# A change to a kernel

A Trainium2 kernel in raw Bass. Each change is traced through the code before it is run; then its result is given, and at the end why.

## The inputs

From the reference program:

~~~python
kernel_name = 'mk_xattn_ffn_d2_seqx_r8_4cc5ed'
~~~

The reference program's inputs, by name, type and shape:

~~~text
x: float32 [32, 128, 128]
ctx_1024: float32 [32, 128, 128]
mask_BxSxS2_ik1: int32 [32, 128, 128]
L0_xattn_Wq: float32 [128, 128]
L0_xattn_Wk: float32 [128, 128]
L0_xattn_Wv: float32 [128, 128]
L0_xattn_Wo: float32 [128, 128]
L0_ffn_W1: float32 [512, 128]
L0_ffn_b1: float32 [512]
L0_ffn_W2: float32 [128, 512]
L0_ffn_b2: float32 [128]
L1_xattn_Wq: float32 [128, 128]
L1_xattn_bq: float32 [128]
L1_xattn_Wk: float32 [32, 128]
L1_xattn_bk: float32 [32]
L1_xattn_Wv: float32 [32, 128]
L1_xattn_bv: float32 [32]
L1_xattn_Wo: float32 [128, 128]
L1_xattn_bo: float32 [128]
L1_xattn_ln_g: float32 [128]
L1_xattn_ln_b: float32 [128]
L1_ffn_wg_red: float32 [16, 128]
L1_ffn_wg: float32 [8, 16]
L1_ffn_w1: float32 [8, 128, 512]
L1_ffn_b1: float32 [8, 512]
L1_ffn_w2: float32 [8, 512, 128]
L1_ffn_b2: float32 [8, 128]
~~~

## The kernel

This version passes the check below. Parts that the changes do not touch are left out, as marked.

~~~python
from contextlib import ExitStack
from functools import partial
import numpy as np
import concourse.bass as bass
from concourse import mybir
ALU = mybir.AluOpType
ACT = mybir.ActivationFunctionType
AX = mybir.AxisListType
F32 = mybir.dt.float32
BF16 = mybir.dt.bfloat16
F16 = mybir.dt.float16
I32 = mybir.dt.int32
B, S, D = 32, 128, 128
HEADS, DK = 16, 8
KV1 = 4
FF = 512
FC = FF // 128
EXPERTS, GATE = 8, 16
QUARTERS = 4
HQ = HEADS // QUARTERS
PAIR = 2 * S
PAIRS = B // 2
BODY = 6
AHEAD = 8
START = -4
EARLY = 8
# ... lines 27 to 31 left out
ONES = float(np.uint32(0x3F803F80).view(np.float32))
STRIDE = 8
MAXROW = SLOTS
TILE = 64
VW = DK + 1
VCOL = 32
# ... lines 38 to 41 left out
SCALE = float(1.0 / np.sqrt(np.float32(DK)))
MASKED = -float(2.0 ** 100)
LN_EPS = 1e-5
RW = 2 * D + 4
SCORE_AT, TOKEN_AT = 2 * D, 2 * D + 1
TOKENS = B * S
BLOCKS = B + EXPERTS - 1
# ... lines 49 to 63 stand in the diff
BIG_ROUND = 12582912.0
def build(nc, a, out):
    ctx = ExitStack()
    with ctx:
        def sb(name, shape, dt=F32):
            return ctx.enter_context(nc.sbuf_tensor(name, shape, dt))
        sems = {}
        def sem(name):
            if name not in sems:
                sems[name] = ctx.enter_context(nc.semaphore(name))
            return sems[name]
        def count(value):
            return max(value, 0) if isinstance(value, int) else value
        SCORE = ctx.enter_context(nc.psum_tensor("score", [128, 2, 512], F32))
        SCORET = ctx.enter_context(nc.psum_tensor("scoreT", [128, 2, 512], F32))
        bank = [SCORE[:, 0, :], SCORE[:, 1, :], SCORET[:, 0, :], SCORET[:, 1, :]]
        bank += [ctx.enter_context(nc.psum_tensor(f"bank{i}", [128, 512], F32)) for i in range(4, 8)]
        PVOUT = bank[4]
        MAXT = bank[7][:, 264:328].bitcast(BF16)
        XNT, VAL = bank[5][:, 0:PAIR], bank[5][:, PAIR:PAIR + D + KV]
        HEADED = bank[4][:, PAIR:PAIR + HEADS * HALF]
# ... lines 85 to 90 stand in the diff
        XR = sb("XR", [128, B, RW])
        X = XR[:, :, D:2 * D]
        LX = XR[:, :, D - EXPERTS:2 * D]
        LOGITS = XR[:, :, D - EXPERTS:D]
        MASK = XR[:].bitcast(BF16)[:, :, 0:S]
# ... lines 96 to 102 stand in the diff
        sinT = sb("sinT", [128, 128])
        W0 = sb("W0", [128, 5, 128])
# ... lines 105 to 117 left out
        F1b = sb("F1b", [128, FC])
        F2 = sb("F2", [128, FC, 128])
# ... lines 120 to 122 left out
        M2 = sb("M2", [128, EXPERTS, FC, 128])
# ... lines 124 to 142 left out
        KVT = sb("KVT", [128, 2, B, KV // 2])
# ... lines 144 to 166 left out
        hT = sb("hT", [128, 2, FC, PAIR])
        qred = sb("qred", [128, 2])
        qgam = sb("qgam", [128, 2])
        We = [sb(f"We{i}", [128, FF + FC + D])[:] for i in range(TURNS)]
        W1e, b1e, b2e = [w[:, 0:FF] for w in We], [w[:, FF:FF + FC] for w in We], [w[:, FF + FC:] for w in We]
        bhT = [P32[:, QUARTERS - 1 + i, :] for i in range(TURNS)]
        XA = [sb(f"XA{i}", [128, D])[:] for i in range(TURNS)]
        XB = [sb(f"XB{i}", [128, RW - D])[:] for i in range(TURNS)]
        bxT = [sb(f"bxT{i}", [128, 128])[:] for i in range(TURNS)]
        by = [sb(f"by{i}", [128, D + 1])[:] for i in range(TURNS)]
# ... lines 177 to 179 left out
        mstats = sb("mstats", [128, B, 6])
        mmv = sb("mmv", [128, B, 2])
# ... lines 182 to 188 stand in the diff
        product = sb("product", [128, MOST, EXPERTS])
        chosen = sb("chosen", [128, MOST, EXPERTS], F16)
        both = sb("both", [128, EXPERTS], F16)
        sums = sb("sums", [128, EXPERTS], F16)
# ... lines 193 to 204 stand in the diff
        early_place = sb("early_place", [1, 3, EARLY_BLOCKS])
# ... lines 206 to 212 stand in the diff
        before = sb("before", [128, 128], F16)
        onesh = sb("onesh", [128, 128], F16)
        rows_d = nc.dram_tensor("expert_rows", [(EXPERTS + 1) * REGION, RW], F32, kind="Internal").ap()
# ... lines 216 to 241 left out
        FIRST_LOADED, LOADED, EXPERTS_LOADED = 16 * len(first_loads), 16 * (len(other_loads) + len(late_loads)), 16 * (len(expert_loads) + PAIRS)
# ... lines 243 to 270 left out
        def body_loop(eng, step, first=-AHEAD, before=None, end=B + 3, nb=NB):
# ... lines 272 to 283 left out
        def body_steps(step, first, end, before=None):
            for t in range(first, end):
                if before and t in before:
                    before[t]()
                run(step, t)
# ... lines 289 to 311 left out
        def every_block(step, first, end):
            for j in range(first, end):
                step(j, j % TURNS, j // TURNS + 1)
        block = ctx.enter_context(nc.Block())
        @block.sync
        def _(sp):
# ... lines 318 to 323 left out
            def attention(L):
# ... lines 325 to 334 left out
                def load_adj(k):
                    p = pair(k)
                    if is_pair(p):
                        row = known(p * 2)
                        sp.dma_start(adj[:, bass.ds(row, 2), :], maskd[:, bass.ds(row, 2), :]).then_inc(sem("adj_loaded"), 16)
                def load_down(k):
                    p = pair(k)
                    if is_pair(p):
                        row = known(p + 0)
                        sp.dma_start(downs[:, bass.ds(row, 1), :, :], downs_d[:, bass.ds(row, 1), :, :]).then_inc(sem("experts_loaded"), 16)
# ... lines 345 to 411 left out
                sp.dma_start(dst, src).then_inc(sem("experts_loaded"), 16)
            sp.wait_ge(sem("zeros_set"), 1)
            sp.dma_start(rows_d[0:DUMMIES * 128, 0:2 * D].rearrange("(n p) w -> p n w", p=128),
                         zero.unsqueeze(1).broadcast_to([128, DUMMIES, 2 * D])).then_inc(sem("rows_blank"), 16)
            sp.dma_start(rows_d[0:DUMMIES * 128, 2 * D:RW], a["tails"][0:DUMMIES * 128]).then_inc(sem("rows_blank"), 16)
            sp.dma_start(blank[:, :, 2 * D:RW], a["tails"][DUMMIES * 128:].rearrange("(e p) w -> p e w", p=128)
                         ).then_inc(sem("tails_loaded"), 16)
# ... lines 419 to 426 left out
            sp.wait_ge(sem("pv_done"), 2 * B)
# ... lines 428 to 432 left out
            body_loop(sp, attention(1))
            def first_row(j):
# ... lines 435 to 447 stand in the diff
                sp.wait_ge(sem("b_transposed"), count(j - TURNS + 1))
                sp.dma_start(XA[r], rows_d[bass.ds(row, 128), 0:D]).then_inc(sem(f"xa_loaded{r}"), 16)
# ... lines 450 to 467 stand in the diff
            def quantize_sums():
                pe.wait_ge(sem("weights_loaded"), LOADED)
                pe.wait_ge(sem("abs_summed"), 2)
                nc.tensor.matmul(SUMS, ones[:], qred[:], start=True, stop=True).then_inc(sem("abs_total"), 1)
            def attention(L, folds={}, between={}):
# ... lines 473 to 476 left out
                WQ, WO = (W0[:, 0, :], W0[:, 4, :]) if L == 0 else (W1Q[:], W1X[:])
                def xn_transposes(k, t):
                    p = pair(k)
                    if is_pair(p):
# ... lines 481 to 487 left out
                        for b in range(2):
                            mm = nc.tensor.transpose(XNT[:, b * S:(b + 1) * S], xn[:, b, :], eye[:])
                        mm.then_inc(sem("xn_transposed"), 1)
                def project_q(k, half):
                    p = pair(k)
                    if is_pair(p) and half <= 1 - L:
# ... lines 494 to 501 left out
                        mm = nc.tensor.matmul(QK[:, half * PAIR:(half + 1) * PAIR], W0[:, 1, :] if half else WQ, xnT[:],
# ... lines 503 to 505 left out
                def base_logits(k, i):
                    p = pair(k)
                    if is_pair(p):
# ... lines 509 to 513 left out
                        mm = nc.tensor.matmul(BASE[:, i * EXPERTS:(i + 1) * EXPERTS], xnT[:, i * S:(i + 1) * S], Wc[:],
# ... lines 515 to 517 left out
                def project_k(k, half):
                    p, b = pair(k), turn(k)
                    if is_pair(p):
# ... lines 521 to 525 left out
                        mm = nc.tensor.matmul(at[:, half * PAIR:(half + 1) * PAIR], W0[:, 2 + half, :], ctxT[b][:],
# ... lines 527 to 584 left out
                    pe.wait_ge(sem("exp_done"), count(2 * (t + T0) + half))
# ... lines 586 to 616 left out
                    pe.wait_ge(sem("exp_done"), 2 * (t + T0) + half + 1)
# ... lines 618 to 625 left out
                    mm.then_inc(sem("pv_done"), 1)
# ... lines 627 to 717 left out
            def ffn(early, between):
                def transposes(p, b):
                    if is_pair(p):
# ... lines 721 to 724 left out
                        for h in range(2):
                            mm = nc.tensor.transpose(f_turned(p, b)[:, h * S:(h + 1) * S], fxn[:, b, h, :], eye[:])
                        mm.then_inc(sem("f_transposed"), 1)
                def up(p, b):
                    if is_pair(p):
                        pe.wait_ge(sem("f_xnT_ready"), p + 1)
                        for c in range(FC):
                            if c % 2 == 0:
                                pe.wait_ge(sem("f_relu"), count(FC * (p - 1) + c + 2))
                            mm = nc.tensor.matmul(f_hidden(p, c), F1[:, c * 128:(c + 1) * 128],
# ... lines 735 to 737 left out
                def down(p, b):
                    pe.wait_ge(sem("f_relu"), FC * (p + 1))
                    for h in range(2):
                        pe.wait_ge(sem("f_added"), count(2 * p + h - 1))
                        for c in range(FC):
                            mm = nc.tensor.matmul(f_result(p, h), hT[:, b, c, h * S:(h + 1) * S], F2[:, c, :],
# ... lines 744 to 761 left out
                def turn_keys():
# ... lines 763 to 765 left out
                    for g in range(GROUPS1):
                        mm = nc.tensor.transpose(bank[5 + g // 4][:, g % 4 * 128:(g % 4 + 1) * 128],
# ... lines 768 to 780 left out
                def first_down():
                    pe.wait_ge(sem("exp_done"), 2 * B)
# ... lines 783 to 789 left out
                between[-2] = partial(down, PAIRS - 2, 0)
                between[-1] = partial(down, PAIRS - 1, 1)
# ... lines 792 to 799 stand in the diff
            def early_turn(j):
                pe.wait_ge(sem(f"xa_loaded{j}"), 16)
                pe.wait_ge(sem("b_xT_ready"), j)
# ... lines 803 to 845 stand in the diff
                        for c in range(FC):
# ... lines 847 to 853 stand in the diff
                        for c in range(FC):
                            mm = nc.tensor.matmul(bank[4 + r][:, 0:D], bhT[r][:, c * 128:(c + 1) * 128],
# ... lines 856 to 866 stand in the diff
            def gate_through():
                pe.wait_ge(sem("gate_unitT"), 1)
                nc.tensor.matmul(FOLD[:, 0:EXPERTS], WGR[:], wgT[:], start=True, stop=True).then_inc(sem("gate_joined"), 1)
            def gate_sums():
                pe.wait_ge(sem("gate_plain"), 1)
                nc.tensor.matmul(FOLD[:, 0:EXPERTS], ones[:], Wcp[:], start=True, stop=True).then_inc(sem("gate_total"), 1)
# ... lines 873 to 880 left out
            def column_sums():
                nc.tensor.matmul(FOLD, ones[:], W1G[:], start=True, stop=True).then_inc(sem("ln_summed"), 1)
            step = attention(0, {B - 8: quantize_sums, B - 6: gate_turn, B - 5: gate_through, B - 4: gate_sums,
                                 B - 3: gate_of_output, B - 2: bias_through, B - 1: column_sums})
            for t in range(-AHEAD, START):
                run(step, t)
            between = {}
            early = attention(1, between=between)
# ... lines 889 to 896 stand in the diff
            act.wait_ge(sem("ones_set"), 1)
            nc.scalar.activation(warm[:, 0:1], ones[:, 0:1], ACT.Exp).then_inc(sem("warm"), 1)
            def attention(L):
# ... lines 900 to 908 left out
                def whole(k, which):
# ... lines 910 to 926 left out
                        act.wait_ge(sem("pv_done"), count(2 * t - 10))
                        nc.scalar.copy(Vc[:, k % BODY, :].rearrange("p (h e) -> p h e", e=VCOL)[:, :, 0:DK],
                                       VAL[:, 0:D].rearrange("p (h d) -> p h d", d=DK)).then_inc(sem("v_ready"), 1)
                def keys_and_values(t):
                    if is_batch(t):
                        row = KVT[:, :, t, :] if isinstance(t, int) else KVT[:, :, bass.ds(t, 1), :].rearrange("p x o n -> p x (o n)")
# ... lines 933 to 937 left out
                        act.wait_ge(sem("pv_done"), count(2 * (t + T0) + half - 2))
# ... lines 939 to 941 left out
                        nc.scalar.activation(P32[:, at:at + 2, :], SCORET[:], ACT.Exp, scale=SCALE).then_inc(sem("exp_done"), 1)
                def evac_outs(t):
                    if is_batch(t):
                        act.wait_ge(sem("pv_done"), 2 * (t + T0) + 2)
# ... lines 946 to 994 left out
                def normals_at(t):
# ... lines 996 to 998 left out
                    for lo, end in UNITS[:3]:
                        first = lo + 2 * (t - end - 6)
# ... lines 1001 to 1039 left out
            def ffn(early):
# ... lines 1041 to 1045 left out
                def relus(p, b):
                    if is_pair(p):
                        for c in range(FC):
                            act.wait_ge(sem("f_up"), 2 * p + c // 2 + 1)
                            act.wait_ge(sem("f_down"), count(2 * (p - 1)))
                            nc.scalar.activation(hT[:, b, c, :], f_hidden(p, c), ACT.Relu,
                                                 bias=F1b[:, c:c + 1]).then_inc(sem("f_relu"), 1)
# ... lines 1053 to 1060 left out
                def whole_keys(n):
                    act.wait_ge(sem("k1_turned"), n + 1)
                    act.wait_ge(sem("pv_done"), 2 * B)
                    nc.scalar.activation(k1full[:, n, :], bank[5 + n][:, :], ACT.Identity, bias=cols[:, 1:2]).then_inc(sem("k1_full"), 1)
# ... lines 1065 to 1072 left out
                    relus(0, 0)
                return {B - 2: first_evac, B: first_relus}, partial(every_pair, step)
# ... lines 1075 to 1109 stand in the diff
                if t == -AHEAD + 2:
                    act.wait_ge(sem("zeros_set"), 1)
                    nc.scalar.copy(Qs[2], blank[:].rearrange("p e w -> p (e w)")[:, 0:HEADS * S // 2].bitcast(BF16).rearrange("p (h s) -> p h s", s=PAIR)).then_inc(sem("stacks_cleared"), 1)
            early = attention(1)
# ... lines 1114 to 1125 stand in the diff
            nc.gpsimd.memset(powers[:, 0:4], -0.5).then_inc(sem("powers_set"), 1)
            nc.gpsimd.memset(powers[:, 4:5], 0.5).then_inc(sem("powers_set"), 1)
            nc.gpsimd.memset(powers[:, 5:9], LN_EPS).then_inc(sem("powers_set"), 1)
            nc.gpsimd.memset(blank[:], 0.0).then_inc(sem("zeros_set"), 1)
# ... lines 1130 to 1140 left out
            def x_shift(name, tiles, n, index):
                nc.gpsimd.tensor_tensor(xsd[:, tiles], xmv[:, tiles, 1], powers[:, 5:6].broadcast_to([128, n]), ALU.add
# ... lines 1143 to 1157 left out
            def attention(L):
# ... lines 1159 to 1161 left out
                def whole(k, which):
# ... lines 1163 to 1206 left out
                def own_values(k):
                    p, j = pair(k), k % BODY
                    if is_pair(p):
                        v = Vc[:, j:j + 2, 0:KV1 * VCOL].rearrange("p b (h e) -> p b h e", e=VCOL)[:, :, :, 0:DK]
                        bias = rowsb[:, 0, 0:KV1 * DK].rearrange("p (h d) -> p h d", d=DK).unsqueeze(1).broadcast_to([128, 2, KV1, DK])
                        pool.wait_ge(sem("kv_ready"), B)
                        pool.wait_ge(sem("pv_done"), max(2 * B, 4 * (p + P0) - 8))
# ... lines 1214 to 1273 left out
            early = attention(1)
# ... lines 1275 to 1316 left out
            body_steps(early, EARLY - AHEAD, LAST, {4: partial(x_scales, PAIRS - 1)})
            def step(j, r, turn):
                pool.wait_ge(sem("b_y_ready"), count(j + 1))
                pool.sem_inc(sem("going_out"), 1)
                at_ = by[r].bitcast(I32)[:, D:D + 1]
                nc.gpsimd.indirect_dma_start(out=out, out_offset=bass.IndirectOffsetOnAxis(ap=at_, axis=0),
                                             in_=by[r][:, 0:D], in_offset=None).then_inc(sem(f"gone_out{r}"), 16)
            every_block(step, 0, BLOCKS)
            for r in range(TURNS):
                pool.wait_ge(sem(f"gone_out{r}"), 16 * (BLOCKS // TURNS))
        @block.vector
        def _(dve):
            nc.vector.memset(ones[:], 1.0).then_inc(sem("ones_set"), 1)
            nc.vector.memset(XR[:, :, SCORE_AT:RW], 0.0).then_inc(sem("tails_cleared"), 1)
            nc.vector.memset(onesh[:], 1.0).then_inc(sem("ones_set"), 1)
            nc.vector.memset(first[:], 0.0).then_inc(sem("ones_set"), 1)
            nc.vector.memset(negp[:], 0.0).then_inc(sem("ones_set"), 1)
            heads = Vc[:].rearrange("p b (h e) -> p (b h) e", e=VCOL)
# ... lines 1335 to 1341 stand in the diff
                    nc.vector.bn_stats(st_[:, i, :], src(i)).then_inc(sem(name + "_stats"), 1)
                dve.wait_ge(sem(name + "_stats"), index * 2 * n + n)
# ... lines 1344 to 1346 left out
            def norm_apply(name, index, n, src, mv_, rs_, dst):
                dve.wait_ge(sem(name + "_rstd"), count(2 * (index + 1)))
                for i in range(n):
                    nc.vector.tensor_scalar(dst(i), src(i), mv_[:, i, 0:1], rs_[:, i:i + 1], ALU.subtract, ALU.mult
                                            ).then_inc(sem(name), 1)
            def attention(L, folds={}, gaps={}):
# ... lines 1353 to 1359 left out
                def rotate(k, which):
# ... lines 1361 to 1368 left out
                    for tab, dst, off in ((cosT, rotA, 0), (sinT, rotB, PAIR)):
                        ins = nc.vector.tensor_tensor(
# ... lines 1371 to 1486 left out
                        dve.wait_ge(sem("counted"), 1)
# ... lines 1488 to 1567 left out
            def ffn(early):
# ... lines 1569 to 1602 left out
                def cut_keys(n):
                    at = slice(n * 512, (n + 1) * 512)
                    dve.wait_ge(sem("k1_high"), n + 1)
                    for dst in (k1pieces[:, 1, at], k1rest[n]):
                        nc.vector.tensor_tensor(dst, k1full[:, n, :], k1pieces[:, 0, at], ALU.subtract).then_inc(sem("k1_pieces"), 1)
                def make_masks(lo, end):
                    dve.wait_ge(sem("adj_loaded"), 16 * PAIRS)
                    for t in range(lo, end, 2):
                        nc.vector.scalar_tensor_tensor(MASK[:, t:t + 2, :], adj[:, t:t + 2, :], 0.0,
                                                       upper[:].unsqueeze(1).broadcast_to([128, 2, 128]), ALU.is_equal, ALU.max
# ... lines 1613 to 1620 left out
                    every_pair(step)
                    dve.wait_ge(sem("f_added"), 2 * PAIRS)
# ... lines 1623 to 1629 stand in the diff
                dve.wait_ge(sem("regions_set"), 4)
                nc.vector.tensor_scalar(n, EARLY_COUNTS, -63.5, 1.0 / 128, ALU.add, ALU.mult).then_inc(sem("placing"), 1)
                dve.wait_ge(sem("placing"), 1)
                nc.vector.tensor_scalar(n, n, BIG_ROUND, None, ALU.add).then_inc(sem("placing"), 1)
                dve.wait_ge(sem("placing"), 2)
                nc.vector.scalar_tensor_tensor(n, n, BIG_ROUND, regions[:], ALU.subtract, ALU.subtract).then_inc(sem("placing"), 1)
                dve.wait_ge(sem("placing"), 3)
                nc.vector.tensor_tensor_scan(early_first[:, 0, 1:EXPERTS + 1], n, zero[:, 0:EXPERTS], 0.0, ALU.add, ALU.add).then_inc(sem("placing"), 1)
                dve.wait_ge(sem("placing"), 4)
                over = [1, EARLY_BLOCKS, EXPERTS]
                nc.vector.tensor_scalar(done[:], early_first[:, 0, 0:EXPERTS], -1.0, float(EARLY_BLOCKS), ALU.mult, ALU.add).then_inc(sem("placing"), 1)
                nc.vector.tensor_tensor(early_past[:, 0], blk[:, 0:EARLY_BLOCKS].unsqueeze(2).broadcast_to(over),
                                        f[:, 0, 1:EXPERTS + 1].unsqueeze(1).broadcast_to(over), ALU.is_ge).then_inc(sem("placing"), 1)
                nc.vector.scalar_tensor_tensor(f[:, 2, 0:EXPERTS], f[:, 0, 0:EXPERTS], -128.0, row_start[:, 0, :], ALU.mult, ALU.add
                                               ).then_inc(sem("placing"), 1)
                dve.wait_ge(sem("placing"), 5)
                nc.vector.scalar_tensor_tensor(done[:], done[:], 0.0, n, ALU.max, ALU.min).then_inc(sem("placing"), 1)
                dve.wait_ge(sem("placing"), 7)
                nc.vector.tensor_reduce(early_place[:, 0, :], early_past[:, 0], AX.X, ALU.add).then_inc(sem("placing"), 1)
                nc.vector.tensor_tensor(early_steps[:], f[:, 2, 1:EXPERTS + 1], f[:, 2, 0:EXPERTS], ALU.subtract).then_inc(sem("placing"), 1)
                dve.wait_ge(sem("placing"), 9)
                nc.vector.tensor_scalar(expert[:, 0:EARLY_BLOCKS], early_place[:, 0, :], float(EXPERTS - 1), None, ALU.min).then_inc(sem("placing"), 1)
                dve.wait_ge(sem("placing"), 10)
                nc.vector.tensor_tensor(early_past[:, 1], early_past[:, 0], early_steps[:].unsqueeze(1).broadcast_to(over), ALU.mult).then_inc(sem("placing"), 1)
                nc.vector.tensor_tensor(left[:], regions[:], done[:], ALU.add).then_inc(sem("placing"), 1)
                dve.wait_ge(sem("placing"), 12)
                nc.vector.tensor_reduce(early_place[:, 1, :], early_past[:, 1], AX.X, ALU.add).then_inc(sem("placing"), 1)
                nc.vector.scalar_tensor_tensor(row_start[:, 1, :], done[0:1, :], 128.0, row_start[:, 0, :], ALU.mult, ALU.add).then_inc(sem("placing"), 1)
                dve.wait_ge(sem("placing"), 14)
                nc.vector.scalar_tensor_tensor(early_place[:, 2, :], blk[:, 0:EARLY_BLOCKS], 128.0, early_place[:, 1, :], ALU.mult, ALU.add).then_inc(sem("placing"), 1)
                dve.wait_ge(sem("placing"), EARLY_PLACED)
                nc.vector.tensor_scalar(base[:, 0:EARLY_BLOCKS], early_place[:, 2, :], f[:, 2, 0:1], None, ALU.add).then_inc(sem("expert_ready"), 1)
            def early_pick(j):
                if j == 0:
                    dve.wait_ge(sem("expert_ready"), 1)
                    dve.wait_ge(sem("experts_loaded"), EXPERTS_LOADED)
                e = dve.value_load(expert[0:1, bass.ds(j, 1)], min_val=0, max_val=EXPERTS - 1)
                nc.vector.tensor_copy(We[j], ME[:, bass.ds(e, 1), :].rearrange("p o n -> p (o n)")).then_inc(sem("b_picked"), 1)
            def early_bias(j):
                dve.wait_ge(sem(f"xb_loaded{j}"), 16)
                nc.vector.tensor_copy(by[j].bitcast(I32)[:, D:D + 1], XB[j].bitcast(I32)[:, TOKEN_AT - D:TOKEN_AT - D + 1]).then_inc(sem("b_numbered"), 1)
# ... lines 1671 to 1723 stand in the diff
                def read_expert(j):
                    if j < BLOCKS:
# ... lines 1726 to 1734 stand in the diff
                                              ).then_inc(sem("b_numbered"), 1)
                        dve.wait_ge(sem("b_picked"), count(j + 1))
# ... lines 1737 to 1752 stand in the diff
                for t in range(lo, end):
# ... lines 1754 to 1825 left out
            def scale_norm():
# ... lines 1827 to 1829 left out
                nc.vector.tensor_scalar(W1G[:], W1X[:], cols[:, 2:3], None, ALU.mult).then_inc(sem("ln_scaled"), 1)
# ... lines 1831 to 1834 left out
            def fold_norm():
                dve.wait_ge(sem("ln_summed"), 2)
                nc.vector.scalar_tensor_tensor(W1X[:], FOLD, -1.0 / D, W1G[:], ALU.mult, ALU.add).then_inc(sem("ln_folded"), 1)
            def regions_set():
                nc.vector.tensor_scalar(regions[:], rank[:], float(REGION // 128), None, ALU.mult).then_inc(sem("regions_set"), 1)
                dve.sem_inc(sem("ranks_read"), 1)
                nc.vector.tensor_scalar(sums[:], rank[:], float(REGION // 128), None, ALU.mult).then_inc(sem("regions_set"), 1)
                nc.vector.memset(early_first[:], 0.0).then_inc(sem("regions_set"), 1)
                nc.vector.tensor_scalar(row_start[:, 0, :], rank[0:1, :], float(REGION), None, ALU.mult).then_inc(sem("regions_set"), 1)
            early = attention(1)
            begin, every = ffn(early)
            body_loop(dve, step, START, {-3: partial(x_group, 2), BODY - 1: sum_weights, B - 8: gate_square, B - 2: partial(begin, 2), B: partial(begin, 3),
# ... lines 1847 to 1854 stand in the diff
    inv = (1.0 / np.power(np.float32(10000.0), np.arange(0, DK, 2, dtype=np.float32) / np.float32(DK))).astype(np.float32)
    f = np.outer(np.arange(S, dtype=np.float32), inv).astype(np.float32)
# ... lines 1857 to 1922 left out
~~~

## The check

Each version is built for the chip and then run in the instruction-level simulator with its race detector on. The run must end, and the outputs must be finite and agree with the reference within bounds. A version can fail by a data race, a semaphore race, a deadlock, NaN or inf, wrong values, a read of memory that it has not written, or a refusal by the build. The simulator fills memory that was never written with NaN and refuses most reads of bytes that still belong to an earlier tile. The race detector takes semaphore waits and drains, with what follows from them, as order. Queue order serves between TensorE's matmuls and transposes, except in the row-tile case below; on another engine it does not order a compute instruction's write after an earlier compute instruction's read, whatever the distance. It also counts as data races, when nothing orders them, two engines on one PSUM bank and 32-partition quadrant, reads included; two matmuls from different row tiles of one tiling mode into one bank and quadrant; and two Pool instructions in which different Q7 cores both read or both write the same 16 partitions, the cores being counted from each operand's start partition. A wait on an engine's compute instruction covers its earlier compute instructions. Most reads of SBUF or PSUM bytes last written under another tensor's name are refused, padding included.

## Change 1, to the kernel above

~~~diff
--- before.py
+++ after.py
@@ -49,15 +49,17 @@
 DUMMIES = BLOCKS - B
 REGION = TOKENS + 128
 TURNS = 3
-WARM = 8
-EARLY_BLOCKS, EARLY_UNIT = 3, 2
+WARM = 12
+EARLY_BLOCKS, EARLY_UNIT = 9, 2
+WHOLE_BLOCKS = B - EXPERTS + 1
 SLOTS_OF_P = 3
 UNITS = ((0, 4), (4, 10), (10, 16), (16, 22), (22, 26), (26, 28), (28, 30), (30, 32))
 UNIT_AT = {end + 3: n for n, (_, end) in enumerate(UNITS)}
 SPREAD, HALF_SPREAD = 3, 4
 PICKED_AT = {at + (2 if n < SPREAD else 1 if n < HALF_SPREAD else 0): n for at, n in UNIT_AT.items()}
-EARLY_PLACED = 16
+EARLY_PLACED, BIASED = 16, 2
 EARLY_TILES = UNITS[EARLY_UNIT][1]
+BLANK_AT = 4
 LATER_BLOCKS = BLOCKS - EARLY_BLOCKS
 MOST = max(end - lo for lo, end in UNITS)
 LAST = B + 6
@@ -85,6 +87,7 @@
         QK = bank[6]
         OUTT, OUTP, OUTX = bank[7][:, 0:128], bank[7][:, 136:264], bank[6][:, 272:408]
         SUMS, FOLD = bank[7][:, 328:330], bank[7][:, 376:512]
+        COUNTS = bank[7][:, 136:136 + EXPERTS]
         EARLY_COUNTS = bank[5][:, PAIR:PAIR + EXPERTS]
         RANKS = bank[7][:, 376:376 + MOST * EXPERTS]
         BASE = bank[6][:, PAIR:PAIR + 2 * EXPERTS]
@@ -96,7 +99,7 @@
         eye = sb("eye", [128, 128])
         eyeb = sb("eyeb", [128, 128], BF16)
         ones = sb("ones", [128, 128])
-        warm = sb("warm", [128, 3])
+        warm = sb("warm", [128, 2])
         negI = sb("negI", [128, 128], BF16)
         upper = sb("upper", [128, 128], BF16)
         cosT = sb("cosT", [128, 128])
@@ -182,7 +185,7 @@
         mrstd = sb("mrstd", [128, B])
         mshift = sb("mshift", [128, B])
         spent = P32[:, 0:2, :].rearrange("p c n -> p (c n)")
-        past = spent[0:1, 0:2 * LATER_BLOCKS * EXPERTS].rearrange("p (i n e) -> p i n e", i=2, e=EXPERTS)
+        past = spent[0:1, 0:4 * LATER_BLOCKS * EXPERTS].rearrange("p (i n e) -> p i n e", i=2, e=2 * EXPERTS)
         lg = sb("lg", [128, MOST, EXPERTS])
         ex = sb("ex", [128, MOST, EXPERTS])
         cand = sb("cand", [128, MOST, EXPERTS])
@@ -193,12 +196,12 @@
         regions = sb("regions", [128, EXPERTS])
         top = sb("top", [128, 3, B])
         sloti = sb("sloti", [128, B], I32)
-        first = sb("first", [128, 3, EXPERTS + 1])
+        first = sb("first", [128, 3, 2 * EXPERTS + 1])
         blank = sb("blank", [128, EXPERTS, RW])
         zero = blank[:, 0, 0:2 * D]
         nothing = blank[:, 0, 0:PAIR // 2].bitcast(BF16)
         blk = sb("blk", [1, BLOCKS])
-        steps = sb("steps", [1, EXPERTS])
+        steps = sb("steps", [1, 2 * EXPERTS])
         place = sb("place", [1, 3, LATER_BLOCKS])
         early_first = sb("early_first", [128, 3, EXPERTS + 1])
         early_past = sb("early_past", [1, 2, EARLY_BLOCKS, EXPERTS])
@@ -206,7 +209,7 @@
         early_steps = sb("early_steps", [1, EXPERTS])
         done = sb("done", [128, EXPERTS])
         left = sb("left", [128, EXPERTS])
-        row_start = sb("row_start", [1, 2, EXPERTS])
+        row_start = sb("row_start", [1, 3, EXPERTS])
         base = sb("base", [1, BLOCKS], I32)
         ends = sb("ends", [1, EXPERTS], I32)
         expert = sb("expert", [1, BLOCKS], I32)
@@ -435,13 +438,14 @@
                 return sp.value_load(base[0:1, bass.ds(j, 1)], min_val=0, max_val=(EXPERTS + 1) * REGION - 128)
             sp.wait_ge(sem("expert_ready"), 1)
             sp.wait_ge(sem("scattered_first"), 16 * EARLY_TILES)
-            for j in range(EARLY_BLOCKS):
+            for j in range(TURNS):
                 row = first_row(j)
                 sp.dma_start(XA[j], rows_d[bass.ds(row, 128), 0:D]).then_inc(sem(f"xa_loaded{j}"), 16)
                 sp.dma_start(XB[j], rows_d[bass.ds(row, 128), D:RW]).then_inc(sem(f"xb_loaded{j}"), 16)
-            sp.wait_ge(sem("tails_loaded"), 16)
-            sp.wait_ge(sem("ends_ready"), 1)
-            for e in range(EXPERTS // 2):
+            def blank_end(e):
+                if e == 0:
+                    sp.wait_ge(sem("tails_loaded"), 16)
+                    sp.wait_ge(sem("ends_ready"), 1)
                 row = sp.value_load(ends[0:1, e:e + 1], min_val=0, max_val=(EXPERTS + 1) * REGION - 128)
                 sp.dma_start(rows_d[bass.ds(row, 128), :], blank[:, e, :]).then_inc(sem("rows_blank"), 16)
             def load_xn(j, r, row):
@@ -450,18 +454,21 @@
             def load_x(j, r, row):
                 sp.wait_ge(sem("b_y_ready"), count(j - TURNS + 1))
                 sp.dma_start(XB[r], rows_d[bass.ds(row, 128), D:RW]).then_inc(sem(f"xb_loaded{r}"), 16)
-            sp.wait_ge(sem("expert_ready"), 2)
-            rows = {r: first_row(EARLY_BLOCKS + r) for r in range(TURNS)}
-            sp.wait_ge(sem("rows_blank"), 16 * (2 + EXPERTS))
-            sp.wait_ge(sem("scattered"), 16 * (B - EARLY_TILES))
+            rows = {}
             def step(j, r, turn):
+                if j + TURNS == EARLY_BLOCKS:
+                    sp.wait_ge(sem("expert_ready"), 2)
+                    sp.wait_ge(sem("scattered"), 16 * (B - EARLY_TILES))
+                if j + TURNS == WHOLE_BLOCKS:
+                    sp.wait_ge(sem("rows_blank"), 16 * (2 + EXPERTS))
                 if j + TURNS < BLOCKS:
-                    if j >= EARLY_BLOCKS:
-                        rows[r] = first_row(j + TURNS)
+                    rows[r] = first_row(j + TURNS)
                     load_xn(j + TURNS, r, rows[r])
-                if EARLY_BLOCKS <= j + 1 < BLOCKS:
+                if TURNS <= j + 1 < BLOCKS:
                     load_x(j + 1, (r + 1) % TURNS, rows[(r + 1) % TURNS])
-            every_block(step, EARLY_BLOCKS - TURNS, BLOCKS)
+                if BLANK_AT <= j < BLANK_AT + 2 * EXPERTS and (j - BLANK_AT) % 2 == 0:
+                    blank_end((j - BLANK_AT) // 2)
+            every_block(step, 0, BLOCKS)
         @block.tensor
         def _(pe):
             pe.wait_ge(sem("first_loaded"), FIRST_LOADED)
@@ -792,8 +799,7 @@
                 return {B - 2: first_transposes, B - 1: first_up, B + 1: first_down}, rest
             def counts():
                 pe.wait_ge(sem("summed"), 2 * len(UNITS))
-                nc.tensor.matmul(bank[6][:, 0:EXPERTS], onesh[:], sums[:], start=True, stop=True
-                                 ).then_inc(sem("counted"), 1)
+                nc.tensor.matmul(COUNTS, onesh[:], sums[:], start=True, stop=True).then_inc(sem("counted"), 1)
             def early_counts():
                 pe.wait_ge(sem("summed"), 2 * (EARLY_UNIT + 1))
                 nc.tensor.matmul(EARLY_COUNTS, onesh[:], sums[:], start=True, stop=True).then_inc(sem("counted"), 1)
@@ -803,43 +809,29 @@
                 nc.tensor.transpose(bank[5][:, 0:128], XA[j], eye[:]).then_inc(sem("b_transposed"), 1)
             def early_up(j):
                 pe.wait_ge(sem("maxima"), 4 * B)
+                pe.wait_ge(sem("exp_done"), 4 * B)
                 pe.wait_ge(sem("b_xT_ready"), j + 1)
                 pe.wait_ge(sem("b_picked"), j + 1)
-                pe.wait_ge(sem("b_gelu"), count(j - 1))
                 for c in range(FC):
-                    mm = nc.tensor.matmul(bank[j % 2][:, c * 128:(c + 1) * 128], W1e[j][:, c * 128:(c + 1) * 128], bxT[j],
+                    mm = nc.tensor.matmul(bank[1 + j][:, c * 128:(c + 1) * 128], W1e[j][:, c * 128:(c + 1) * 128], bxT[j],
                                           start=True, stop=True)
                 mm.then_inc(sem("b_up"), 1)
-            def early_down(j):
-                pe.wait_ge(sem("experts_loaded"), EXPERTS_LOADED)
-                e = pe.value_load(expert[0:1, bass.ds(j, 1)], min_val=0, max_val=EXPERTS - 1)
-                pe.wait_ge(sem("exp_done"), 4 * B)
-                pe.wait_ge(sem("b_y_ready"), count(j - 1))
-                pe.wait_ge(sem("b_gelu"), j + 1)
-                for c in range(FC):
-                    mm = nc.tensor.matmul(bank[2 + j % 2][:, 0:D], bhT[j][:, c * 128:(c + 1) * 128],
-                                          M2[:, bass.ds(e, 1), c:c + 1, :].rearrange("p o c n -> p (o c n)"),
-                                          start=(c == 0), stop=(c == FC - 1))
-                mm.then_inc(sem("b_down"), 1)
             def early_blocks():
                 early_up(0)
                 early_turn(1)
                 early_up(1)
                 early_turn(2)
-            def more_early_blocks():
-                early_down(0)
+            def last_counts():
                 early_up(2)
-                early_down(1)
+                counts()
             def experts():
                 def step(j, r, turn):
                     n1, n2 = (r + 1) % TURNS, (r + 2) % TURNS
-                    if j + 2 < BLOCKS:
+                    if TURNS <= j + 2 < BLOCKS:
                         pe.wait_ge(sem(f"xa_loaded{n2}"), 16 * (turn + (r + 2) // TURNS))
                         pe.wait_ge(sem("b_xT_ready"), count(j + 2))
                         nc.tensor.transpose(bank[0][:, 0:128], XA[n2], eye[:]).then_inc(sem("b_transposed"), 1)
-                    if EARLY_BLOCKS <= j + 1 < BLOCKS:
-                        if j + 1 == EARLY_BLOCKS:
-                            pe.wait_ge(sem("b_y_ready"), EARLY_BLOCKS)
+                    if TURNS <= j + 1 < BLOCKS:
                         if j + 2 >= BLOCKS:
                             pe.wait_ge(sem("b_xT_ready"), j + 2)
                         pe.wait_ge(sem("b_picked"), count(j + 2))
@@ -847,7 +839,9 @@
                             mm = nc.tensor.matmul(bank[1 + n1][:, c * 128:(c + 1) * 128], W1e[n1][:, c * 128:(c + 1) * 128], bxT[n1],
                                                   start=True, stop=True)
                         mm.then_inc(sem("b_up"), 1)
-                    if EARLY_BLOCKS <= j < BLOCKS:
+                    if 0 <= j < BLOCKS:
+                        if j == EARLY_BLOCKS:
+                            pe.wait_ge(sem("expert_ready"), 2)
                         e = pe.value_load(expert[0:1, bass.ds(j, 1)], min_val=0, max_val=EXPERTS - 1)
                         pe.wait_ge(sem("b_y_ready"), count(j + 1 - TURNS))
                         pe.wait_ge(sem("b_gelu"), count(j + 1))
@@ -856,11 +850,11 @@
                                                   M2[:, bass.ds(e, 1), c:c + 1, :].rearrange("p o c n -> p (o c n)"),
                                                   start=(c == 0), stop=(c == FC - 1))
                         mm.then_inc(sem("b_down"), 1)
-                pe.wait_ge(sem("expert_ready"), 2)
                 for _ in range(WARM):
                     nc.tensor.matmul(bank[7][:, 0:128], ones[:], eye[:], start=True, stop=True)
-                early_down(EARLY_BLOCKS - 1)
-                every_block(step, EARLY_BLOCKS - 2, BLOCKS)
+                pe.wait_ge(sem("experts_loaded"), EXPERTS_LOADED)
+                pe.wait_ge(sem("expert_ready"), 1)
+                every_block(step, 0, BLOCKS)
             def gate_turn():
                 pe.wait_ge(sem("gate_unit"), 5)
                 nc.tensor.transpose(FOLD[0:GATE, 0:EXPERTS], wgs[:, 1, :], eye[0:EXPERTS, 0:EXPERTS]).then_inc(sem("gate_T"), 1)
@@ -889,8 +883,8 @@
             at_end, rest = ffn(early, between)
             body_loop(pe, step, START, at_end)
             rest()
-            body_steps(early, EARLY - AHEAD, LAST, {B - 6: early_counts, B: partial(early_turn, 0), B + 1: early_blocks,
-                                                    B + 2: more_early_blocks, B + 4: counts})
+            body_steps(early, EARLY - AHEAD, LAST, {B - 6: early_counts, B + 1: partial(early_turn, 0), B + 2: early_blocks,
+                                                    B + 4: last_counts})
             experts()
         @block.scalar
         def _(act):
@@ -1075,35 +1069,21 @@
             def early_turned(j):
                 act.wait_ge(sem("b_transposed"), j + 1)
                 nc.scalar.copy(bxT[j], bank[5][:, 0:128]).then_inc(sem("b_xT_ready"), 1)
-            def early_gelu(j):
-                act.wait_ge(sem("pv_done"), 4 * B)
-                act.wait_ge(sem("b_up"), j + 1)
-                for c in range(FC):
-                    ins = nc.scalar.activation(bhT[j][:, c * 128:(c + 1) * 128], bank[j % 2][:, c * 128:(c + 1) * 128],
-                                               ACT.Gelu, bias=b1e[j][:, c:c + 1])
-                ins.then_inc(sem("b_gelu"), 1)
-            def early_blocks():
-                early_turned(1)
-                nc.scalar.activation(warm[:, 1:2], ones[:, 0:1], ACT.Gelu).then_inc(sem("warm"), 1)
-            def more_early_blocks():
-                early_gelu(0)
-                early_turned(2)
-                early_gelu(1)
-                nc.scalar.activation(warm[:, 2:3], ones[:, 0:1], ACT.Exp).then_inc(sem("warm"), 1)
             def experts():
                 def step(j, r, turn):
                     n1, n2 = (r + 1) % TURNS, (r + 2) % TURNS
-                    if j + 2 < BLOCKS:
+                    if TURNS <= j + 2 < BLOCKS:
                         act.wait_ge(sem("b_transposed"), count(j + 3))
                         nc.scalar.copy(bxT[n2], bank[0][:, 0:128]).then_inc(sem("b_xT_ready"), 1)
-                    if EARLY_BLOCKS <= j + 1 < BLOCKS:
+                    if 0 <= j + 1 < BLOCKS:
                         act.wait_ge(sem("b_up"), count(j + 2))
                         for c in range(FC):
                             ins = nc.scalar.activation(bhT[n1][:, c * 128:(c + 1) * 128], bank[1 + n1][:, c * 128:(c + 1) * 128],
                                                        ACT.Gelu, bias=b1e[n1][:, c:c + 1])
                         ins.then_inc(sem("b_gelu"), 1)
-                early_gelu(EARLY_BLOCKS - 1)
-                every_block(step, EARLY_BLOCKS - 2, BLOCKS)
+                nc.scalar.activation(warm[:, 1:2], ones[:, 0:1], ACT.Gelu).then_inc(sem("warm"), 1)
+                act.wait_ge(sem("pv_done"), 4 * B)
+                every_block(step, -1, BLOCKS)
             step = attention(0)
             for t in range(-AHEAD, START):
                 run(step, t)
@@ -1114,12 +1094,8 @@
             at_end, rest = ffn(early)
             body_loop(act, step, START, at_end, nb=NB - 1)
             rest()
-            body_steps(early, EARLY - AHEAD, LAST, {B: partial(early_turned, 0), B + 1: early_blocks, B + 2: more_early_blocks})
-            act.wait_ge(sem("tails_loaded"), 16)
-            act.wait_ge(sem("ends_ready"), 1)
-            for e in range(EXPERTS // 2, EXPERTS):
-                row = act.value_load(ends[0:1, e:e + 1], min_val=0, max_val=(EXPERTS + 1) * REGION - 128)
-                nc.scalar.dma_start(rows_d[bass.ds(row, 128), :], blank[:, e, :]).then_inc(sem("rows_blank"), 16)
+            body_steps(early, EARLY - AHEAD, LAST, {B + 1: partial(early_turned, 0), B + 3: partial(early_turned, 1),
+                                                     B + 4: partial(early_turned, 2)})
             experts()
         @block.gpsimd
         def _(pool):
@@ -1335,7 +1311,7 @@
             nc.vector.memset(heads[:, :, DK + 1:VCOL], 0.0).then_inc(sem("ones_set"), 1)
             nc.vector.memset(heads[:, :, DK], 1.0).then_inc(sem("ones_set"), 1)
             dve.wait_ge(sem("ones_set"), 6)
-            nc.vector.memset(first[0:1, 2, EXPERTS:EXPERTS + 1], -128.0 * (B - EARLY_BLOCKS)).then_inc(sem("ones_set"), 1)
+            nc.vector.memset(first[0:1, 2, 2 * EXPERTS:2 * EXPERTS + 1], -128.0 * (B - EARLY_BLOCKS)).then_inc(sem("ones_set"), 1)
             dve.wait_ge(sem("ones_set"), 7)
             def norm_stats(name, index, n, src, st_, mv_):
                 for i in range(n):
@@ -1623,7 +1599,7 @@
                 return begin, rest
             def end_rows():
                 dve.wait_ge(sem("counted"), 2)
-                nc.vector.tensor_scalar(ends[:], bank[6][0:1, 0:EXPERTS], 0.0, None, ALU.add).then_inc(sem("ends_ready"), 1)
+                nc.vector.tensor_scalar(ends[:], COUNTS[0:1], 0.0, None, ALU.add).then_inc(sem("ends_ready"), 1)
             def early_table():
                 n, f = early_first[:, 1, 0:EXPERTS], early_first[0:1]
                 dve.wait_ge(sem("counted"), 1)
@@ -1671,53 +1647,51 @@
                 dve.wait_ge(sem("b_picked"), j + 1)
                 nc.vector.scalar_tensor_tensor(XB[j][:, 0:D], b2e[j], XB[j][:, SCORE_AT - D:SCORE_AT - D + 1],
                                                XB[j][:, 0:D], ALU.mult, ALU.add).then_inc(sem("b_biased"), 1)
-            def early_y(j):
-                dve.wait_ge(sem("b_biased"), j + 1)
-                dve.wait_ge(sem("b_down"), j + 1)
-                nc.vector.scalar_tensor_tensor(by[j][:, 0:D], bank[2 + j % 2][:, 0:D], XB[j][:, SCORE_AT - D:SCORE_AT - D + 1],
-                                               XB[j][:, 0:D], ALU.mult, ALU.add).then_inc(sem("b_y_ready"), 1)
             def early_picks():
                 early_pick(0)
                 early_pick(1)
             def early_biases():
                 early_bias(0)
                 early_bias(1)
-            def bias_and_y():
-                early_bias(2)
-                early_y(0)
-            def end_and_y():
-                end_rows()
-                early_y(1)
             def table():
-                c = bank[6][:, 0:EXPERTS]
-                n = first[:, 1, 0:EXPERTS]
-                nc.vector.tensor_scalar(n, c, 63.5, 1.0 / 128, ALU.add, ALU.mult).then_inc(sem("placing"), 1)
-                dve.wait_ge(sem("placing"), EARLY_PLACED + 1)
-                nc.vector.tensor_scalar(n, n, BIG_ROUND, None, ALU.add).then_inc(sem("placing"), 1)
+                n = first[:, 1, :]
+                whole, part = n[:, 0:EXPERTS], n[:, EXPERTS:2 * EXPERTS]
+                segments = 2 * EXPERTS
+                nc.vector.tensor_scalar(whole, COUNTS, -63.5, 1.0 / 128, ALU.add, ALU.mult).then_inc(sem("placing"), 1)
+                nc.vector.tensor_scalar(part, COUNTS, 63.5, 1.0 / 128, ALU.add, ALU.mult).then_inc(sem("placing"), 1)
                 dve.wait_ge(sem("placing"), EARLY_PLACED + 2)
-                nc.vector.scalar_tensor_tensor(n, n, BIG_ROUND, left[:], ALU.subtract, ALU.subtract).then_inc(sem("placing"), 1)
+                nc.vector.tensor_scalar(n[:, 0:segments], n[:, 0:segments], BIG_ROUND, None, ALU.add).then_inc(sem("placing"), 1)
                 dve.wait_ge(sem("placing"), EARLY_PLACED + 3)
-                nc.vector.tensor_tensor_scan(first[:, 0, 1:EXPERTS + 1], n, zero[:, 0:EXPERTS], 0.0, ALU.add, ALU.add).then_inc(sem("placing"), 1)
-                dve.wait_ge(sem("placing"), EARLY_PLACED + 4)
-                over = [1, LATER_BLOCKS, EXPERTS]
+                nc.vector.tensor_tensor(part, part, whole, ALU.subtract).then_inc(sem("placing"), 1)
+                nc.vector.tensor_scalar(row_start[:, 2, :], n[0:1, 0:EXPERTS], -BIG_ROUND, 128.0, ALU.add, ALU.mult).then_inc(sem("placing"), 1)
+                dve.wait_ge(sem("placing"), EARLY_PLACED + 5)
+                nc.vector.scalar_tensor_tensor(whole, whole, BIG_ROUND, left[:], ALU.subtract, ALU.subtract).then_inc(sem("placing"), 1)
+                dve.wait_ge(sem("placing"), EARLY_PLACED + 6)
+                nc.vector.tensor_tensor_scan(first[:, 0, 1:segments + 1], n[:, 0:segments], zero[:, 0:segments], 0.0, ALU.add, ALU.add
+                                             ).then_inc(sem("placing"), 1)
+                dve.wait_ge(sem("placing"), EARLY_PLACED + 7)
+                over = [1, LATER_BLOCKS, segments]
                 later = blk[:, 0:LATER_BLOCKS]
                 nc.vector.tensor_tensor(past[:, 0], later.unsqueeze(2).broadcast_to(over),
-                                        first[0:1, 0, 1:EXPERTS + 1].unsqueeze(1).broadcast_to(over), ALU.is_ge).then_inc(sem("placing"), 1)
-                nc.vector.scalar_tensor_tensor(first[0:1, 2, 0:EXPERTS], first[0:1, 0, 0:EXPERTS], -128.0, row_start[:, 1, :],
-                                               ALU.mult, ALU.add).then_inc(sem("placing"), 1)
-                dve.wait_ge(sem("placing"), EARLY_PLACED + 5)
+                                        first[0:1, 0, 1:segments + 1].unsqueeze(1).broadcast_to(over), ALU.is_ge).then_inc(sem("placing"), 1)
+                nc.vector.scalar_tensor_tensor(first[0:1, 2, 0:segments], first[0:1, 0, 0:segments], -128.0,
+                                               row_start[:, 1:3, :].rearrange("p i e -> p (i e)"), ALU.mult, ALU.add).then_inc(sem("placing"), 1)
+                dve.wait_ge(sem("placing"), EARLY_PLACED + 8)
                 nc.vector.tensor_reduce(place[:, 0, :], past[:, 0], AX.X, ALU.add).then_inc(sem("placing"), 1)
-                dve.wait_ge(sem("placing"), EARLY_PLACED + 6)
-                nc.vector.tensor_tensor(steps[:], first[0:1, 2, 1:EXPERTS + 1], first[0:1, 2, 0:EXPERTS], ALU.subtract).then_inc(sem("placing"), 1)
-                dve.wait_ge(sem("placing"), EARLY_PLACED + 7)
-                nc.vector.tensor_scalar(expert[:, EARLY_BLOCKS:], place[:, 0, :], float(EXPERTS - 1), None, ALU.min).then_inc(sem("placing"), 1)
-                dve.wait_ge(sem("placing"), EARLY_PLACED + 8)
+                dve.wait_ge(sem("placing"), EARLY_PLACED + 9)
+                nc.vector.tensor_tensor(steps[:], first[0:1, 2, 1:segments + 1], first[0:1, 2, 0:segments], ALU.subtract).then_inc(sem("placing"), 1)
+                dve.wait_ge(sem("placing"), EARLY_PLACED + 10)
+                nc.vector.scalar_tensor_tensor(place[:, 2, :], past[:, 0, :, EXPERTS - 1], -float(EXPERTS), place[:, 0, :], ALU.mult, ALU.add
+                                               ).then_inc(sem("placing"), 1)
+                dve.wait_ge(sem("placing"), EARLY_PLACED + 11)
                 nc.vector.tensor_tensor(past[:, 1], past[:, 0], steps[:].unsqueeze(1).broadcast_to(over), ALU.mult).then_inc(sem("placing"), 1)
-                dve.wait_ge(sem("placing"), EARLY_PLACED + 10)
+                dve.wait_ge(sem("placing"), EARLY_PLACED + 12)
+                nc.vector.tensor_scalar(expert[:, EARLY_BLOCKS:], place[:, 2, :], float(EXPERTS - 1), None, ALU.min).then_inc(sem("placing"), 1)
+                dve.wait_ge(sem("placing"), EARLY_PLACED + 13)
                 nc.vector.tensor_reduce(place[:, 1, :], past[:, 1], AX.X, ALU.add).then_inc(sem("placing"), 1)
-                dve.wait_ge(sem("placing"), EARLY_PLACED + 11)
+                dve.wait_ge(sem("placing"), EARLY_PLACED + 15)
                 nc.vector.scalar_tensor_tensor(place[:, 2, :], later, 128.0, place[:, 1, :], ALU.mult, ALU.add).then_inc(sem("placing"), 1)
-                dve.wait_ge(sem("placing"), EARLY_PLACED + 12)
+                dve.wait_ge(sem("placing"), EARLY_PLACED + 16)
                 nc.vector.tensor_scalar(base[:, EARLY_BLOCKS:], place[:, 2, :], first[0:1, 2, 0:1], None, ALU.add).then_inc(sem("expert_ready"), 1)
             def experts():
                 known = {}
@@ -1726,9 +1700,9 @@
                         known["e"] = dve.value_load(expert[0:1, bass.ds(j, 1)], min_val=0, max_val=EXPERTS - 1)
                 def step(j, r, turn):
                     n2 = (r + 2) % TURNS
-                    if j + 2 < BLOCKS:
+                    if TURNS <= j + 2 < BLOCKS:
                         nc.vector.tensor_copy(We[n2], ME[:, bass.ds(known["e"], 1), :].rearrange("p o n -> p (o n)")).then_inc(sem("b_picked"), 1)
-                    if EARLY_BLOCKS <= j < BLOCKS:
+                    if BIASED <= j < BLOCKS:
                         dve.wait_ge(sem(f"xb_loaded{r}"), 16 * turn)
                         dve.wait_ge(sem(f"gone_out{r}"), count(16 * (turn - 1)))
                         nc.vector.tensor_copy(by[r].bitcast(I32)[:, D:D + 1], XB[r].bitcast(I32)[:, TOKEN_AT - D:TOKEN_AT - D + 1]
@@ -1737,16 +1711,13 @@
                         nc.vector.scalar_tensor_tensor(XB[r][:, 0:D], b2e[r], XB[r][:, SCORE_AT - D:SCORE_AT - D + 1],
                                                        XB[r][:, 0:D], ALU.mult, ALU.add).then_inc(sem("b_biased"), 1)
                     read_expert(j + 3)
-                    if EARLY_BLOCKS <= j < BLOCKS:
+                    if 0 <= j < BLOCKS:
                         dve.wait_ge(sem("b_biased"), count(j + 1))
                         dve.wait_ge(sem("b_down"), count(j + 1))
                         nc.vector.scalar_tensor_tensor(by[r][:, 0:D], bank[4 + r][:, 0:D], XB[r][:, SCORE_AT - D:SCORE_AT - D + 1],
                                                        XB[r][:, 0:D], ALU.mult, ALU.add).then_inc(sem("b_y_ready"), 1)
                 dve.wait_ge(sem("expert_ready"), 2)
-                read_expert(EARLY_BLOCKS)
-                every_block(step, EARLY_BLOCKS - 2, EARLY_BLOCKS)
-                early_y(EARLY_BLOCKS - 1)
-                every_block(step, EARLY_BLOCKS, BLOCKS)
+                every_block(step, 0, BLOCKS)
             def x_group(g):
                 lo, end = GROUPS[g]
                 dve.wait_ge(sem(f"x_loaded{lo // (B // X_CHUNKS)}"), 16)
@@ -1847,8 +1818,8 @@
                                          B + 1: regions_set})
             every()
             dve.wait_ge(sem("regions_set"), 2)
-            body_steps(early, EARLY - AHEAD, LAST, {B - 2: early_table, B - 1: early_picks, B: partial(early_pick, 2), B + 1: early_biases,
-                                                    B + 4: bias_and_y, B + 5: end_and_y})
+            body_steps(early, EARLY - AHEAD, LAST, {B - 2: early_table, B + 1: early_picks, B + 2: partial(early_pick, 2), B + 3: early_biases,
+                                                    B + 5: end_rows})
             table()
             experts()
 def rope_tables():
~~~

### Trace

1. The diff, hunk by hunk.
- Constants: WARM 8→12, EARLY_BLOCKS 3→9, new WHOLE_BLOCKS=25, BIASED=2, BLANK_AT=4. LATER_BLOCKS becomes 30.
- PSUM: COUNTS = `bank[7][:, 136:144]` replaces `bank[6][:, 0:EXPERTS]`.
- SBUF: `warm` shrinks; `past` is 2×30×16; `first`, `steps` and `row_start` grow.
- sync: loads for blocks 0..2 stay up front; `blank_end` moves into the steps; the waits on `expert_ready` 2, `scattered` and `rows_blank` move inside.
- tensor: `counts` writes COUNTS; `early_up` goes to banks 1..3; `early_down` is removed; the WARM matmuls lose `expert_ready` 2 in front of them; the schedule shifts.
- scalar: early gelus removed, `early_turned` at B+1, B+3, B+4; blank DMAs removed.
- vector: the memset column moves, `end_rows` reads COUNTS, `table` has 16 segments, and steps start from 0.

2. Sizes. `past` needs 4·30·8 = 960 fp32. `spent` is two slices of P32, and a `bhT` slice holds FC·128 = 512 columns, so 1024 are present. With e=16 and i=2, n=30. `zero[:, 0:16]` lies inside 256 zeroed columns. These fit.

3. Are nine early blocks always available? Sixteen tiles give 2048 tokens. The eight remainders sum to a multiple of 128 and at most 8·127=1016, hence at most 896, seven blocks. Full blocks are then at least 16−7=9. For all 32 tiles they are at least 25 = WHOLE_BLOCKS. Both constants hold.

4. Table arithmetic. COUNTS holds a region's end row. `whole` rounds (x−63.5)/128, a floor; `part` rounds (x+63.5)/128, a ceiling; their difference is 0 or 1. `row_start[:, 2, :]` is floor·128, the partial block's first row. Expert is the segment count less 8 once `past[..., 7]` is set; all past gives 16−8=8, clamped to 7. Dummy base is 128·(j'−23), with j' from 23 to 29, so rows 0 to 768. That agrees with seven dummies.

5. `placing` by hand, beyond 16: whole 1, part 2, BIG 3, difference 4, row_start 5, whole 6, scan 7, past 8, first2 9, reduce 10, steps 11, place2 12, past1 13, expert 14, reduce 15, place2 16. The rewrite of `whole` waits +5, after both of its readers. The second `place2` write waits +15, beyond the expert read at +14. `base` waits +16. Each reader has its wait.

6. sync. Step 0 loads block 3 after `b_transposed` 1. `rows` for block j+1 was set at step j−2, so step 2 finds row 3. Step 6 (block 9) waits `expert_ready` 2 and `scattered` 256. Blank writes come at j=4,6,...,18, eight of them; step 22 waits 160 = 16·10. Blocks before 25 are whole, so their rows are disjoint from rows at the ends.

7. Expert pipeline start. ACT step −1 does gelu(0) after `b_up` 1 and `pv_done` 4B. PE step 0 needs `b_gelu` 1. DVE step 0 has bias 0 already and reads expert 3; step 1 picks block 3 into `We[0]`. Could that overwrite a live `b1e[0]`? DVE step 0 waited `b_down` 1, which PE gives after `b_gelu` 1 and up(0). Closed. Block 2 is biased at step 2 with `xb_loaded2` 16. PE step 1 transposes block 3 after `xa_loaded0` 32 and `b_xT_ready` 3; step 2 writes bank 1 after gelu 2 was waited in step 1.

8. `early_up` writes banks 1, 2, 3. Their score readers finished: `maxima` 4B and `exp_done` 4B stand in front. `early_up(1)` at PE's B+2 needs `b_xT_ready` 2, which ACT gives at B+3, after its own step B+2. Does that ACT step need PE's step B+2? The deciding lines of the attention stages are left out, so a cycle is neither shown nor excluded.

9. COUNTS now shares bank 7 with OUTT, OUTP, RANKS, SUMS and FOLD. Whether the last RANKS read precedes `summed` 16 is in left-out lines.

10. Another user of bank 7 is printed: `nc.tensor.matmul(bank[7][:, 0:128], ones[:], eye[:], start=True, stop=True)`, twelve times, at the head of PE's `experts()`. Columns 0:128 do not touch 136:144, but the bank is the same and all 128 partitions are written. The Trainium skill's PSUM page says two engines on one bank and quadrant collide even at different columns, reads included.

11. Who reads COUNTS, and when? `end_rows` at DVE's B+5 reads `COUNTS[0:1]` after `counted` 2. Then `table()` reads all partitions of COUNTS twice, for `whole` and `part`. PE issues `counts` at B+4, runs steps B+4 and B+5, then goes straight to the WARM loop.

12. Is there an edge from the DVE reads to WARM? The old `pe.wait_ge(sem("expert_ready"), 2)` stood before the loop and is gone. `experts_loaded` and `expert_ready` 1 come after the loop, and `expert_ready` 1 precedes the reads anyway. The `expert_ready` 2 wait is at j==9. A body step of PE would have to wait for an increment from `table()`, which stands after all of DVE's body steps; the printed `placing`, `ends_ready` and `expert_ready` increments have no such waiter there in print.

13. Is there an edge the other way, WARM before the reads? DVE waits only `counted` 2, met by the counts matmul itself, which precedes WARM. A wait on it covers PE's earlier instructions, not later ones. In `table()` only `placing` waits appear. So the DVE reads and the twelve bank 7 writes are unordered on every schedule. In the version before, counts lay in bank 6 and WARM waited for the finished table; both protections are removed together.

14. Remaining places: down(0..2) writes banks 4, 5, 6. Down(1) on bank 5 follows `early_turned` reads through `b_xT_ready` 3, already waited in PE step 1. Early table indices with nine blocks use the same code and waits.

15. Weighing. The table's values, block counts and DMA order hold. The possible cycle around B+2 rests on lines not printed. The bank 7 conflict between WARM matmuls and DVE reads of COUNTS follows from printed lines and depends on no data. The forecast is a data race reported on PSUM bank 7.

Verdict before the run: it fails with a data race (chance of passing: 7 in 100).

### Result

The version failed with a data race.

~~~text
PsumBankConflict: PSUM bank conflict (core 0): DVE READ(bank7) and the earlier PE WRITE(bank7) both use PSUM bank 7, partitions 0-31, and nothing orders them: the earlier instruction is PE instruction #4034 and engine DVE is only synchronized with PE instructions through #4025.
Prior Instruction I-6662 :  PE Matmult out=[dt.float32@bank7_set:[[512, 128], [1, 128]]] in=[dt.float32@eye_set:[[128, 128], [1, 128]], dt.float32@ones_set:[[128, 128], [1, 128]]] start_tensor_calc=True stop_tensor_calc=True tile_size=(128, 128) tile_position=(0, 0) 
Current Instruction I-14800 : DVE TensorScalarPtr wait:S[counted]>=2 out=[dt.int32@ends_set:[[8, 1], [1, 8]]] in=[dt.float32@bank7_set+136:[[512, 1], [1, 8]], 0] op0=AluOpType.add reverse0=False op1=AluOpType.bypass reverse1=False apply_transpose=False is_tensor_scalar_addr=False is_scalar_tensor_tensor=False is_tensor_tensor_scan=False negate_second_output=False  update:S[ends_ready]++1
~~~

## Trying a fix

Steps 10 to 13 found this fault. PE #4034, a matmul of `ones` and `eye`, is a WARM write; DVE I-14800 is `end_rows` reading COUNTS at bank 7 column 136, synchronized through #4025. WARM needs a bank DVE and ACT have finished with: bank 0, after `maxima` 4B.

~~~diff
--- before.py
+++ after.py
@@ -852,5 +852,5 @@
                         mm.then_inc(sem("b_down"), 1)
                 for _ in range(WARM):
-                    nc.tensor.matmul(bank[7][:, 0:128], ones[:], eye[:], start=True, stop=True)
+                    nc.tensor.matmul(bank[0][:, 0:128], ones[:], eye[:], start=True, stop=True)
                 pe.wait_ge(sem("experts_loaded"), EXPERTS_LOADED)
                 pe.wait_ge(sem("expert_ready"), 1)
~~~

`early_up` has PE wait for `maxima` and `exp_done` 4B, so the score reads of bank 0 are over; its next user is PE's own transpose of block 3, and ACT reads only after `b_transposed` 4. Bank 7 then gets no write in `experts()`, and WARM still needs no finished table. The left-out last attention steps may still touch bank 7 beside COUNTS, or close the cycle of step 8; that is the main risk. Chance of passing: 77 in 100.

The patched version passed the check.

The run confirms that with WARM in bank 0 the check finds no conflict, and that the steps left out hold none on bank 7 beside `COUNTS`; the patched version was not run on a chip. The patch cures the fault, adds no wait, and keeps WARM ahead of the finished table. That the score reads of bank 0 end with `maxima` 4B rested on left-out lines. No other printed place needs mending.

## Why change 1 failed

The deciding rule is in the check: two engines, one bank and quadrant, no order. The Trainium skill's page on PSUM agrees: disjoint columns still collide, and readers mostly get wrong data when the accesses overlap. Before the change the counts lay in bank 6, and `expert_ready` 2 held WARM back. A chip could be harmed whenever timing overlaps the accesses (not run).

The trace in hindsight. The forecast was right. Steps 10 to 13 decided it. Step 12 argues mainly from `table()`; for the reported read, which sits before DVE's step B+5, it rests on the printed increments having no PE waiter, with body steps left out. The message confirms that gap for `end_rows()`. Step 8's possible cycle is settled by the patched version, which keeps the same schedule of early turns and ups and ends. Step 9 rested on left-out lines; the patched version keeps `COUNTS` in bank 7 and passes, so the check finds no conflict with the bank's other users.

To carry over. When a PSUM result moves to another bank, or a wait in front of warm-up matmuls is removed, list every access to that bank in the same 32-partition quadrants, dummy matmuls included, and find the semaphore wait that orders each against the result's accesses on another engine, even when the columns are disjoint.
